# A change to a kernel

A Trainium2 kernel in raw Bass. Each change is traced through the code before it is run; then its result is given, and at the end why.

## The inputs

From the reference program:

~~~python
kernel_name = 'mk_perceiver_d2_seqx_r4_f9fba0'
~~~

The reference program's inputs, by name, type and shape:

~~~text
x: float32 [1, 256, 512]
ctx_2048: float32 [1, 4096, 512]
L0_xattn_Wq: float32 [512, 2048]
L0_xattn_Wk: float32 [512, 2048]
L0_xattn_Wv: float32 [512, 2048]
L0_xattn_Wo: float32 [2048, 512]
L0_attn_W_qkv: float32 [512, 1536]
L0_attn_W_out: float32 [512, 512]
L0_attn_b_out: float32 [512]
L0_ffn_W_up: float32 [512, 512]
L0_ffn_W_down: float32 [512, 512]
L0_ffn_W_gate: float32 [8, 512]
L0_ffn_W_expert: float32 [512, 512]
L1_xattn_W_qkv: float32 [1536, 512]
L1_xattn_W_o: float32 [512, 512]
L1_xattn_beta_q: float32 []
L1_xattn_beta_k: float32 []
L1_xattn_gate: float32 []
L1_xattn_log_tau: float32 []
L1_attn_W_qkv: float32 [512, 1536]
L1_attn_b_qkv: float32 [1536]
L1_attn_W_proj: float32 [512, 512]
L1_attn_b_proj: float32 [512]
L1_ffn_router_w: float32 [64, 512]
L1_ffn_w1: float32 [64, 192, 512]
L1_ffn_v1: float32 [64, 192, 512]
L1_ffn_w2: float32 [64, 192, 512]
~~~

## The kernel

This version passes the check below. Parts that the changes do not touch are left out, as marked.

~~~python
from contextlib import ExitStack
import numpy as np
import concourse.bass as bass
from concourse import mybir
F32 = mybir.dt.float32
F32R = mybir.dt.float32r
BF16 = mybir.dt.bfloat16
U32 = mybir.dt.uint32
ALU = mybir.AluOpType
ACT = mybir.ActivationFunctionType
AX = mybir.AxisListType
P = 128
T, D = 256, 512
TT, DT = T // P, D // P
# ... lines 15 to 32 left out
def matmuls(e, dst, terms):
    for n, (lhs, rhs) in enumerate(terms):
# ... lines 35 to 38 left out
class Steps:
    def __init__(self, sem):
        self.sem, self.count = sem, 0
    def done(self, instruction):
        self.count += 1
        instruction.then_inc(self.sem, 1)
    def wait(self, e):
        e.wait_ge(self.sem, self.count)
def build(nc, a, out):
    ctx = ExitStack()
    with ctx:
        def sems(names):
            return [ctx.enter_context(nc.semaphore(n)) for n in names.split()]
        def sb(name, shape, dt=F32, scope=ctx):
            return scope.enter_context(nc.sbuf_tensor(name, shape, dt))
        places = [0]
        def place(offset, *specs):
            places[0] += 1
            with ExitStack() as scope:
                if offset:
                    sb(f"gap{places[0]}", [P, offset // 4], F32, scope)
                return [sb(n, shape, dt, scope) for n, shape, dt in specs]
# ... lines 61 to 72 left out
        twin = ctx.enter_context(nc.psum_tensor("bank67", [P, 1024], F32))
        consts_set, = sems("consts_set")
        ln_var, ln_rstd, ln_xn, ln_turned, ln_xT, vector_step = sems("ln_var ln_rstd ln_xn ln_turned ln_xT vector_step")
        own = Steps(vector_step)
# ... lines 77 to 84 left out
        def norm_stats(e, n, i):
            own.done(e.bn_stats(stats[:, i, :], x[:, i, :]))
            own.wait(e)
            own.done(e.bn_aggr(meanvar[:, i, :], stats[:, i, :]))
            own.wait(e)
            e.tensor_scalar(vareps[:, i:i + 1], meanvar[:, i, 1:2], EPS, None, ALU.add).then_inc(ln_var, 1)
        def norm_apply(e, n, i, xn):
            e.wait_ge(ln_rstd, TT * n + i + 1)
            e.tensor_scalar(xn[:, i, :], x[:, i, :], meanvar[:, i, 0:1], rstd[:, i:i + 1], ALU.subtract, ALU.mult).then_inc(ln_xn, 1)
# ... lines 94 to 99 left out
        def stay_awake(e, bank, count):
            for _ in range(count):
                e.matmul(bank[:, 0:P], ident[:], ident[:], start=True, stop=True)
# ... lines 103 to 166 left out
        qo_value = {which: 16 * (n + 1) for n, which in enumerate(qo_order)}
        landing = {0: (0, 16), 1: (1, 16), 2: (2, 16), 3: (0, 32), 4: (2, 32), 5: (0, 48), 6: (2, 48), 7: (0, 64)}
        CTX_HALVES = (slice(0, DT // 2), slice(DT // 2, DT))
        def chunk(j):
            return slice(j * CH, (j + 1) * CH)
# ... lines 172 to 178 left out
        def of_chunk(j, m=None):
            return slice(j * CT, (j + 1) * CT) if m is None else slice(j * CT + m * CT // 2, j * CT + (m + 1) * CT // 2)
# ... lines 181 to 209 left out
        def half_place(i):
            g, k = divmod(i, 2 * DT)
            return g + 2, k // 2, slice(k % 2 * HALF, (k % 2 + 1) * HALF)
        def halves_done(i):
            return 1 + DT + i
        WV_HALVES = (slice(0, DT // 2), slice(DT // 2, DT))
# ... lines 216 to 324 left out
        def tensor_cross(e):
# ... lines 326 to 334 left out
            def project_k(h, j):
# ... lines 336 to 343 left out
                for c in range(DT):
# ... lines 345 to 347 left out
                    for m, (l, r) in enumerate(three):
                        t = e.matmul(banks[b][:], l, r, start=(c == 0 and m == 0), stop=(c == DT - 1 and m == 2))
                t.then_inc(k_projected, 1)
            def scores(h, j):
# ... lines 352 to 358 left out
                for i in range(CT):
                    kk = slice(i * P, (i + 1) * P)
                    t = matmuls(e, twin[:, i * T:(i + 1) * T], three_pass([((hi[:, kk], lo[:, kk]), (q_hi[:], q_lo[:]))]))
                t.then_inc(scored, 1)
            def project_v(u):
                g, kt = divmod(u, KVT)
                j, kk = kt // CT, slice(kt % CT * P, (kt % CT + 1) * P)
# ... lines 366 to 368 left out
                for c in range(DT):
# ... lines 370 to 374 left out
                    for m, (l, r) in enumerate(three):
# ... lines 376 to 409 left out
            def finish_head(h):
                e.wait_ge(o_moved, h + 1)
                if h < XH - 1:
                    columns_of_sums(h, slice(0, P))
# ... lines 414 to 420 left out
                if h == XH - 1:
                    columns_of_sums(h, slice(0, 1))
            e.wait_ge(consts_set, IDENT_SET)
            stay_awake(e, banks[0], 17)
# ... lines 425 to 469 left out
            stay_awake(e, banks[K_BANK], 6)
# ... lines 471 to 473 left out
        def scalar_cross(e):
# ... lines 475 to 490 left out
            def round_q(h):
# ... lines 492 to 494 left out
                e.activation(q_hi[:], banks[Q_BANK][:, 0:T], ACT.Copy, scale=Q_SCALE).then_inc(q_rounded, 1)
            def round_ctx(j):
                b, value = landing[j]
                for n, cs in enumerate(CTX_HALVES if j == 0 else (slice(0, DT),)):
# ... lines 499 to 634 left out
        def vector_cross(e):
# ... lines 636 to 648 left out
            def split_q(h):
                e.wait_ge(q_rounded, h + 1)
                e.scalar_tensor_tensor(q_lo[:], banks[Q_BANK][:, 0:T], Q_SCALE, q_hi[:].bitcast(F32),
                                       ALU.mult, ALU.subtract).then_inc(q_split, 1)
            def split_ctx(j):
                b, _ = landing[j]
                for n, cs in enumerate(CTX_HALVES if j == 0 else (slice(0, DT),)):
# ... lines 656 to 663 left out
            def keep_max(h, j):
# ... lines 665 to 671 left out
                else:
                    for two in (Sj[:, 0:2], Sj[:, 2:4]):
                        own.wait(e)
                        own.done(e.tensor_tensor(mx[:], mx[:], two, ALU.max))
                if j == NCH - 1:
                    own.wait(e)
# ... lines 678 to 681 left out
                    e.tensor_reduce(mxr[:], mx[:].rearrange("p a t -> p t a"), AX.X, ALU.max).then_inc(max_folded, 1)
            def keep_last_max():
                own.wait(e)
                e.wait_ge(max_ready, XH - 1)
                own.done(e.tensor_reduce(mxr[:], mx[:].rearrange("p a t -> p t a"), AX.X, ALU.max))
                own.wait(e)
                e.wait_ge(scored, NH)
                own.done(e.tensor_reduce(mx[:, 0, :], twin[:].rearrange("p (a t) -> p t a", t=T), AX.X, ALU.max))
                own.wait(e)
# ... lines 691 to 699 left out
            def sum_e(h, j):
# ... lines 701 to 707 left out
                else:
                    for m, two in enumerate((Sj[:, 0:2], Sj[:, 2:4])):
# ... lines 710 to 723 left out
            def move_o(h):
# ... lines 725 to 727 left out
                e.tensor_reduce(oT[:], banks[O_BANK][:].rearrange("p (a t) -> p t a", t=T), AX.X, ALU.add).then_inc(o_moved, 1)
            def fold_sum(h):
# ... lines 730 to 732 left out
                e.tensor_reduce(esum_t[:], esum[:].rearrange("p a t -> p t a"), AX.X, ALU.add).then_inc(sum_folded, 1)
# ... lines 734 to 738 left out
            def add_tile(h, i):
                e.wait_ge(y_projected, h + 1)
                e.wait_ge(sum_inverted, h + 1)
                e.scalar_tensor_tensor(x[:, i, :], banks[Y_BANKS[i]][:], small[:, i:i + 1], x[:, i, :],
                                       ALU.mult, ALU.add).then_inc(x_added, 1)
# ... lines 744 to 851 left out
            own.done(e.tensor_scalar(ones_r[:], ident[:], 0.0, 1.0, ALU.mult, ALU.add))
            own.wait(e)
# ... lines 854 to 932 left out
        def att_memory(tag):
            return place(
                WORK, (f"{tag}w_qkv", [P, 3, DT, D], F32), (f"{tag}w_out", [P, DT, D], F32), (f"{tag}b_out", [P, D], F32),
                (f"{tag}b_qk", [P, 8], F32), (f"{tag}b_v", [P, D], F32), (f"{tag}xn", [P, TT, D], F32),
                (f"{tag}qkT", [P, 8, T], F32), (f"{tag}v", [P, TT, D], F32), (f"{tag}q8", [P, 4, T], BF16), (f"{tag}k8", [P, 4, T], BF16),
                (f"{tag}v8", [P, TT, D], F32), (f"{tag}eT", [P, RING, TT * T], F32), (f"{tag}inv", [P, T], F32),
                (f"{tag}mx", [P, 2, TT, SHG], F32), (f"{tag}rest", [P, TT, SHG], F32), (f"{tag}sc", [P, 32], F32))
        att_mem = (att_memory("l0_"), att_memory("l1_"))
        w_gate, w_router = place(WORK + 82 * KB, ("w_gate", [P, DT, NE0], F32), ("w_router", [P, DT, E], F32))
        negs, negsT, ones_bf, ident_bf, ones_32 = place(
            WORK + 82 * KB + 4 * (DT * NE0 + DT * E), ("negs", [P, 2, TT, P], BF16), ("negsT", [P, 2, T], BF16),
            ("ones_bf", [P, P], BF16), ("ident_bf", [P, P], BF16), ("ones_32", [P, SHD], F32))
        att_w_in = sems("att_wq_in att_wk_in att_wv_in")
        att_wout_in, att_b_in = sems("att_wout_in att_b_in")
        ATT_B, ATT_W = (16, 64), (16, 48)
        qk_projected, qk_moved, av_projected, av_moved = sems("qk_projected qk_moved av_projected av_moved")
        mag_found, mag_max, quant_scaled, quant_mag, quant_val, quant_done = sems(
            "mag_found mag_max quant_scaled quant_mag quant_val quant_done")
        as_done, as_max, as_negs, as_turned, as_moved, as_doneT, as_raised, as_summed, as_weighed, ao_moved = sems(
            "as_done as_max as_negs as_turned as_moved as_doneT as_raised as_summed as_weighed ao_moved")
        att_out, att_added = sems("att_out att_added")
        W_BANK = twin[:, D:2 * D]
        def row_bank(r):
            return banks[r % 3][:]
        def turned_bank(r):
            return banks[3 + r][:] if r < 3 else twin[:, 0:D]
        def sum_bank(f):
            return W_BANK[:, T:2 * T] if f < 2 else banks[(0, 5)[f - 2]][:, 0:T]
        def value_bank(f):
            return W_BANK[:, 0:T] if f < 3 else banks[4][:, 0:T]
        def qk_bank(k, n):
            return banks[n][:] if k == 0 or n in (0, 2) else (banks[3][:], twin[:, 0:D])[n // 2]
        def v_bank(k, i):
            return banks[4 + i][:] if k == 0 or i == 0 else W_BANK
        OUT_OF = (banks[2], banks[1])
        QK_ORDER = ((1, 3, 5, 7), (1, 5, 3, 7))
        def head_rows(r):
            return slice(SHD * r, SHD * (r + 1))
        def project_qk(e, k, features, lo, hi):
            w = att_mem[k][0]
            for f in features:
                if f % 4 == 0:
                    e.wait_ge(att_w_in[f // 4], ATT_W[k])
                t = matmuls(e, qk_bank(k, f // 2)[:, f % 2 * T + lo:f % 2 * T + hi],
                            [(w[:, f // 4, c, f % 4 * P:(f % 4 + 1) * P], xT[:, c, lo:hi]) for c in range(DT)])
                if f % 2 and hi == T:
                    t.then_inc(qk_projected, 1)
        def project_values(e, k, i):
            w = att_mem[k][0]
            e.wait_ge(att_w_in[2], ATT_W[k])
            e.wait_ge(ln_xT, TT * (1 if k == 0 else 4) + i + 1)
            matmuls(e, v_bank(k, i), [(xT[:, c, i * P:(i + 1) * P], w[:, 2, c, :]) for c in range(DT)]).then_inc(av_projected, 1)
        def gpsimd_attention(e, k):
            e.memset(negs[:], 0.0).then_inc(consts_set, 1)
            if k == 0:
                e.memset(ones_bf[:], 1.0).then_inc(consts_set, 1)
                e.memset(ones_32[:], 1.0).then_inc(consts_set, 1)
                e.wait_ge(consts_set, IDENT_SET)
                e.tensor_copy(ident_bf[:], ident[:]).then_inc(consts_set, 1)
        def sync_attention(e, k):
            w, w_out, b_out, b_qk, b_v = att_mem[k][:5]
            tag = ("l0_", "l1_")[k]
            for n in range(3):
                if k == 0:
                    e.wait_ge(e_split, reached(TAIL + 2 * n + 1))
                else:
                    e.wait_ge(att_w_in[n], 32)
                    e.wait_ge(p_turns, NCH * (n // 2 + 1))
                e.dma_start(w[:, n], a[tag + "wqkv"][:, :, n * D:(n + 1) * D]).then_inc(att_w_in[n], 16)
            if k == 0:
                e.wait_ge(e_split, reached(NH - 1))
            e.dma_start(w_out[:], a[tag + "wout"]).then_inc(att_wout_in, 16)
            if k == 0:
                e.wait_ge(x_added, CROSS_DONE)
            e.dma_start(b_out[:], a[tag + "bout"].partition_broadcast(P)).then_inc(att_b_in, 16)
            if k == 1:
                e.dma_start(b_qk[:], a["l1_bqk"]).then_inc(att_b_in, 16)
                e.dma_start(b_v[:], a["l1_bv"].partition_broadcast(P)).then_inc(att_b_in, 16)
        def tensor_attention(e, k):
            w, w_out, _, _, _, xn, qkT, v, q8, k8, v8, eT, _, _, _, _ = att_mem[k]
            qs, ks, vs = (q8, k8, v8) if k == 0 else (qkT[:, 0:4, :], qkT[:, 4:8, :], v)
            base = SH * k
            def scores(f, heads):
                if heads[0]:
# ... lines 1017 to 1022 stand in the diff
                        t = e.matmul(row_bank(r)[:, n * T:(n + 1) * T], qs[rows, f, n * P:(n + 1) * P], ks[rows, f, :], start=True, stop=True)
                t.then_inc(as_done, 1)
            def turn_maxima(f):
                if f:
                    e.wait_ge(as_raised, base + SHG * (f - 1) + 1)
                elif k:
                    e.wait_ge(qk_moved, 4 * k + 3)
                e.wait_ge(as_negs, 4 * k + f + 1)
                for n in range(TT):
                    t = e.matmul(turned_bank(0)[:, n * P:(n + 1) * P], negs[:, f % 2, n, :], ident_bf[:], start=True, stop=True)
                t.then_inc(as_turned, 1)
            def scores_turned(f):
                e.wait_ge(as_moved, 4 * k + f + 1)
                if f:
                    e.wait_ge(as_raised, base + SHG * f)
                elif k:
                    e.wait_ge(qk_moved, 4 * (k + 1))
                for kt in range(TT):
                    for r in range(SHG):
                        rows = head_rows(r)
                        e.matmul(turned_bank(r)[:, kt * T:(kt + 1) * T], ks[rows, f, kt * P:(kt + 1) * P], qs[rows, f, :],
                                 start=True, stop=False)
                    for r in range(SHG):
                        three = slice(SHD * r, SHD * r + 3)
                        t = e.matmul(turned_bank(r)[:, kt * T:(kt + 1) * T], ones_bf[three, :], negsT[three, f % 2, :],
                                     start=False, stop=True)
                t.then_inc(as_doneT, 1)
            def weigh_group(f):
# ... lines 1051 to 1057 stand in the diff
                    e.wait_ge(ao_moved, 4 * k + 1)
                if f == 2:
                    e.wait_ge(as_max, base + SH)
                for kt in range(TT):
                    for r in range(SHG):
                        t = e.matmul(sum_bank(f)[head_rows(r)], ones_32[:], eT[:, (SHG * f + r) % RING, kt * T:(kt + 1) * T],
                                     start=(kt == 0), stop=(kt == TT - 1))
                t.then_inc(as_summed, 1)
                if f == 2:
                    e.wait_ge(ao_moved, 4 * k + 2)
                for kt in range(TT):
                    for r in range(SHG):
                        h = SHG * f + r
                        t = e.matmul(value_bank(f)[head_rows(r)], vs[:, kt, h * SHD:(h + 1) * SHD], eT[:, h % RING, kt * T:(kt + 1) * T],
                                     start=(kt == 0), stop=(kt == TT - 1))
                t.then_inc(as_weighed, 1)
            def project_out(i, c):
                e.wait_ge(ao_moved, 4 * k + c + 1)
                t = e.matmul(OUT_OF[i][:], xT[:, c, i * P:(i + 1) * P], w_out[:, c, :], start=(c == 0), stop=(c == DT - 1))
                if c == DT - 1:
                    t.then_inc(att_out, 1)
            if k == 0:
                stay_awake(e, banks[0], 12)
                norm_turn(e, 1, 0, xn, banks[0])
                stay_awake(e, banks[3], 2)
                e.wait_ge(ln_xT, TT + 1)
                project_qk(e, k, (0, 1), 0, P)
                norm_turn(e, 1, 1, xn, banks[2])
                project_qk(e, k, (2, 3), 0, P)
# ... lines 1087 to 1094 stand in the diff
                e.wait_ge(ln_xT, TT * 5)
# ... lines 1096 to 1105 stand in the diff
                e.wait_ge(qk_moved, 4 * k + 2)
                scores(0, (0, 1, 2))
                project_qk(e, k, (6,), P, T)
                scores(0, (3,))
                project_qk(e, k, (7,), P, T)
            for f in range(4):
                if f + 1 < 4:
                    if f + 1 == 2 and k:
                        e.wait_ge(qk_moved, 4 * (k + 1))
                    if f < 2 and k == 0:
                        stay_awake(e, W_BANK, (7, 2)[f])
                    scores(f + 1, (0, 1, 2))
                else:
                    e.wait_ge(as_max, base + SH)
                    e.wait_ge(att_wout_in, 16 * (k + 1))
                if f == 1 and k == 0:
                    stay_awake(e, W_BANK, 2)
                turn_maxima(f)
                if f < 2 and k == 0:
                    stay_awake(e, W_BANK, 3 - f)
                if f == 3:
                    project_out(0, 0)
                scores_turned(f)
                if f == 1 and k == 0:
                    stay_awake(e, W_BANK, 7)
                elif f == 2 and k == 0:
                    e.wait_ge(ao_moved, 1)
                    stay_awake(e, W_BANK, 3)
                if f + 1 < 4:
                    scores(f + 1, (3,))
                if f == 0 and k:
                    project_values(e, k, 1)
                if f:
                    weigh_group(f - 1)
            project_out(1, 0)
            weigh_group(3)
            project_out(0, 1)
            project_out(0, 2)
            project_out(0, 3)
# ... lines 1145 to 1150 stand in the diff
        def scalar_attention(e, k):
# ... lines 1152 to 1165 stand in the diff
                    t = e.copy(qkT[:, f - 1:f + 1, :].rearrange("p a t -> p (a t)"), qk_bank(k, f // 2))
                else:
                    for g in (f - 1, f):
                        t = e.activation(qkT[:, g, :], qk_bank(k, f // 2)[:, (g % 2) * T:(g % 2 + 1) * T], ACT.Identity, bias=b_qk[:, g:g + 1])
                t.then_inc(qk_moved, 1)
            def move_maxima(f):
                e.wait_ge(as_turned, 4 * k + f + 1)
                if f >= 2:
                    e.wait_ge(as_doneT, 4 * k + f - 1)
                e.copy(negsT[:, f % 2, :], turned_bank(0)[:, 0:T]).then_inc(as_moved, 1)
            def raise_head(f, r):
                h = SHG * f + r
                if r == 0:
                    e.wait_ge(as_doneT, 4 * k + f + 1)
# ... lines 1180 to 1186 stand in the diff
                for i in range(TT):
                    norm_move(e, 1, i, banks[2 * i][:])
            else:
                norm_move(e, 4, 1, av_bank(1))
                e.wait_ge(att_b_in, ATT_B[1])
            for f in QK_ORDER[k][0:2]:
                move_qk(f)
            if k == 0:
                scale_to_e4m3(0)
            for f in QK_ORDER[k][2:4]:
                move_qk(f)
            if k == 0:
                scale_to_e4m3(1)
# ... lines 1200 to 1219 stand in the diff
                own.wait(e)
# ... lines 1221 to 1233 stand in the diff
                e.scalar_tensor_tensor(o, m, 1.5 * 2.0 ** 14, t, ALU.max, ALU.subtract).then_inc(quant_done, 1)
            def maxima(f, heads):
                e.wait_ge(as_done, 2 * (4 * k + f) + (2 if heads[0] else 1))
                if f >= 2 and not heads[0]:
                    e.wait_ge(as_negs, 4 * k + f - 1)
                for r in heads:
                    e.tensor_reduce(mx[:, f % 2, :, r], row_bank(r).rearrange("p (n t) -> p n t", n=TT), AX.X, ALU.max).then_inc(as_max, 1)
            def split_maxima(f):
                parts = negs[:, f % 2].rearrange("p n (r c) -> p n r c", c=SHD)
                if f >= 2:
                    e.wait_ge(as_turned, 4 * k + f - 1)
                e.wait_ge(as_max, SH * k + SHG * (f + 1))
                own.done(e.tensor_scalar(parts[:, :, :, 0], mx[:, f % 2], -1.0, None, ALU.mult))
                own.wait(e)
                own.done(e.scalar_tensor_tensor(rest[:], mx[:, f % 2], -1.0, parts[:, :, :, 0], ALU.mult, ALU.subtract))
                own.wait(e)
                own.done(e.tensor_copy(parts[:, :, :, 1], rest[:]))
                own.wait(e)
                e.tensor_tensor(parts[:, :, :, 2], rest[:], parts[:, :, :, 1], ALU.subtract).then_inc(as_negs, 1)
            def normalise(f):
                e.wait_ge(as_summed, 4 * k + f + 1)
                if f < 2:
                    e.wait_ge(as_weighed, 4 * k + f + 1)
                if f:
                    e.wait_ge(ao_moved, 4 * k + f)
                own.done(e.reciprocal(inv[:], sum_bank(f)))
                own.wait(e)
                e.wait_ge(as_weighed, 4 * k + f + 1)
                e.scalar_tensor_tensor(xT[:, f, :], value_bank(f), sc[:, 5:6] if k == 0 else 1.0, inv[:],
                                       ALU.mult, ALU.mult).then_inc(ao_moved, 1)
            def add_v_bias(i):
                e.wait_ge(av_projected, TT * k + i + 1)
                e.tensor_tensor(v[:, i, :], v_bank(k, i), b_v[:], ALU.add).then_inc(av_moved, 1)
# ... lines 1267 to 1299 stand in the diff
            if k == 0:
                e.wait_ge(att_b_in, ATT_B[0])
            for i in range(TT):
                own.done(e.tensor_tensor(x[:, i, :], x[:, i, :], b_out[:], ALU.add))
            normalise(2)
            normalise(3)
            own.wait(e)
            n_norm, xn_next = ((2, xn3), (5, xn6))[k]
            for i in range(TT):
                n = TT * k + i
                e.wait_ge(att_out, n + 1)
                e.tensor_tensor(x[:, i, :], OUT_OF[i][:], x[:, i, :], ALU.add).then_inc(att_added, 1)
                e.wait_ge(att_added, n + 1)
                norm_stats(e, n_norm, i)
                norm_apply(e, n_norm, i, xn_next)
        def gpsimd_quantise(e):
            sc = att_mem[0][-1]
            for n in range(3):
                e.wait_ge(mag_found, n + 1)
                e.partition_all_reduce(sc[:, n:n + 1], sc[:, 10 + n:11 + n], P, bass.bass_isa.ReduceOp.max).then_inc(mag_max, 1)
        w_up, w_down, w_exp, _, hT, xn3, g3 = place(
            WORK, ("w_up", [P, DT, D], F32), ("w_down", [P, DT, D], F32), ("w_exp", [P, DT, D], F32),
            ("gap_wout", [P, DT * D + 2 * D + 8], F32),
            ("hT", [P, DT, T], F32), ("xn3", [P, TT, D], F32), ("g3", [P, 64], F32))
        landed = {"w_up": (wk_in, 16 * XH + 16), "w_down": (wv_in, 16 * (halves_done(2 * DT * (QUADS - 2)) + 1)), "w_exp": (wqo_in, 16 * len(qo_order) + 16),
                  "w_gate": (x_in, 32), "w_q4": (att_w_in[0], 32), "w_o4": (att_w_in[1], 32), "scalars": (att_w_in[2], 32),
                  "router": (x_in, 48)}
        up_ready, up_moved, gate_ready, gate_best, gate_neg, gate_raised = sems(
            "up_ready up_moved gate_ready gate_best gate_neg gate_raised")
        exp_ready, exp_added, down_ready, ffn_added = sems("exp_ready exp_added down_ready ffn_added")
        def sync_ffn(e):
            e.wait_ge(av_projected, TT)
            e.dma_start(w_up[:], a["w_up"]).then_inc(wk_in, 16)
            e.dma_start(w_down[:], a["w_down"]).then_inc(wv_in, 16)
            e.dma_start(w_exp[:], a["w_exp"]).then_inc(wqo_in, 16)
            e.dma_start(w_gate[:], a["w_gate"]).then_inc(x_in, 16)
        EXP_BANKS = (5, 3)
        def tensor_ffn(e):
            def gate(i):
                e.wait_ge(*landed["w_gate"])
                if i:
                    e.wait_ge(gate_best, i)
                matmuls(e, banks[2][:, 0:NE0], [(xT[:, c, i * P:(i + 1) * P], w_gate[:, c, :]) for c in range(DT)]).then_inc(gate_ready, 1)
            def expert(i):
                e.wait_ge(*landed["w_exp"])
                matmuls(e, banks[EXP_BANKS[i]][:], [(xT[:, c, i * P:(i + 1) * P], w_exp[:, c, :]) for c in range(DT)]).then_inc(exp_ready, 1)
            def down(i):
                e.wait_ge(*landed["w_down"])
                if i:
                    e.wait_ge(ffn_added, i)
                matmuls(e, banks[4][:], [(hT[:, c, i * P:(i + 1) * P], w_down[:, c, :]) for c in range(DT)]).then_inc(down_ready, 1)
            norm_turn(e, 2, 0, xn3, banks[0])
            stay_awake(e, banks[4], 2)
            e.wait_ge(ln_xT, TT * 2 + 1)
            gate(0)
            expert(0)
            norm_turn(e, 2, 1, xn3, banks[1])
            stay_awake(e, banks[4], 2)
            e.wait_ge(ln_xT, TT * 3)
            e.wait_ge(*landed["w_up"])
            for f in range(DT):
                t = matmuls(e, banks[f // 2][:, f % 2 * T:(f % 2 + 1) * T],
                            [(w_up[:, c, f * P:(f + 1) * P], xT[:, c, :]) for c in range(DT)])
                if f % 2:
                    t.then_inc(up_ready, 1)
            gate(1)
            e.wait_ge(up_moved, DT // 2)
            down(0)
            expert(1)
            down(1)
        def scalar_ffn(e):
            def weights(i):
                o = 32 * i
                e.wait_ge(gate_neg, i + 1)
                e.activation(g3[:, o + 10:o + 12], g3[:, o:o + 2], ACT.Exp, bias=g3[:, o + 8:o + 9],
                             accum_out=g3[:, o + 12:o + 13]).then_inc(gate_raised, 1)
            norm_move(e, 2, 0, banks[0][:])
            norm_move(e, 2, 1, banks[1][:])
            weights(0)
            for f in range(1, DT, 2):
# ... lines 1380 to 1382 left out
        def vector_ffn(e):
            def weights(i):
# ... lines 1385 to 1388 left out
                e.tensor_scalar(g3[:, o + 8:o + 9], g3[:, o:o + 1], -1.0, None, ALU.mult).then_inc(gate_neg, 1)
                e.wait_ge(gate_raised, i + 1)
                own.done(e.reciprocal(g3[:, o + 13:o + 14], g3[:, o + 12:o + 13]))
                own.wait(e)
                own.done(e.tensor_scalar(g3[:, o + 14:o + 16], g3[:, o + 10:o + 12], g3[:, o + 13:o + 14], None, ALU.mult))
                own.wait(e)
                own.done(e.tensor_reduce(g3[:, o + 16:o + 17], g3[:, o + 14:o + 16], AX.X, ALU.add))
                own.wait(e)
            def add_expert(i):
                e.wait_ge(exp_ready, i + 1)
                e.scalar_tensor_tensor(x[:, i, :], banks[EXP_BANKS[i]][:], g3[:, 32 * i + 16:32 * i + 17], x[:, i, :],
                                       ALU.mult, ALU.add).then_inc(exp_added, 1)
# ... lines 1401 to 1442 left out
        def strided(n):
            first = n // BPC * CH + n % BPC
            return slice(first, n // BPC * CH + CH, BPC)
        def quarter(n):
            return slice(n * NKV // QUARTERS, (n + 1) * NKV // QUARTERS)
# ... lines 1448 to 1461 left out
        def tensor_memory(e):
            def score_tile(i):
                tok = slice(i * P, (i + 1) * P)
# ... lines 1465 to 1502 left out
            def project_q4(i):
                tok = slice(i * P, (i + 1) * P)
# ... lines 1505 to 1510 left out
            stay_awake(e, twin, 2)
            project_q4(0)
            norm_turn(e, 3, 1, xn4, banks[1])
            stay_awake(e, banks[score4_bank(0)], 4)
# ... lines 1515 to 1534 left out
            project_values(e, 1, 0)
        def scalar_memory(e):
            def store(i, j):
# ... lines 1538 to 1541 left out
                e.activation(S1[:, i, chunk(j)], banks[score4_bank(n)][:], ACT.Copy, scale=col4(12)).then_inc(m_stored, 1)
# ... lines 1543 to 1558 left out
            def round_q4(i):
                tok = slice(i * P, (i + 1) * P)
# ... lines 1561 to 1563 left out
            e.activation(col4(4), col4(2), ACT.Exp, scale=-1.0).then_inc(coef_raised, 1)
# ... lines 1565 to 1586 left out
        def vector_memory(e):
            def split_q4(i):
                tok = slice(i * P, (i + 1) * P)
# ... lines 1590 to 1615 left out
            def best_of_tile(i):
                e.wait_ge(m_kept, NCH * (i + 1))
                own.done(e.tensor_reduce(best(i, 10), cand[:, i, :].rearrange("p (n k) -> p n k", k=8)[:, :, 7], AX.X, ALU.max))
                for r in range(ROUNDS):
                    own.wait(e)
                    own.done(e.max(best(i, 0, 8), cand[:, i, :]))
                    own.wait(e)
                    if r == 0:
                        e.tensor_scalar(best(i, 8), best(i, 0), -1.0, None, ALU.mult).then_inc(best_max, 1)
# ... lines 1625 to 1630 left out
                own.wait(e)
                own.done(e.tensor_copy(flags[0:1, i:i + 1], best(i, 12)[0:1, :]))
                own.wait(e)
# ... lines 1634 to 1636 left out
            def mask_tile(i):
                for n in range(QUARTERS):
                    e.wait_ge(p_raised, QUARTERS * i + n + 1)
                    e.scalar_tensor_tensor(S1[:, i, quarter(n)], S1[:, i, quarter(n)], best(i, 9), ex4[:, quarter(n)], ALU.is_ge, ALU.mult,
                                           accum_out=sums4[:, i, n:n + 1]).then_inc(p_kept, 1)
                e.wait_ge(p_kept, QUARTERS * (i + 1))
                own.done(e.tensor_reduce(best(i, 14), sums4[:, i, :], AX.X, ALU.add))
                own.wait(e)
                e.reciprocal(best(i, 15), best(i, 14)).then_inc(p_inverted, 1)
            def av_tile(i):
                e.wait_ge(m_weighed, i + 1)
                e.wait_ge(p_inverted, i + 1)
                e.tensor_scalar(av[:, i, :], banks[4 + i][:], best(i, 15), None, ALU.mult).then_inc(av_ready, 1)
# ... lines 1650 to 1661 left out
        def find_coefficient(e):
            e.wait_ge(coef_raised, 1)
            own.done(e.tensor_scalar(col4(6), col4(4), 1.0, None, ALU.add))
            own.wait(e)
            own.done(e.reciprocal(col4(7), col4(6)))
            own.wait(e)
            own.done(e.tensor_scalar(col4(8), col4(7), -1.0, 1.0, ALU.mult, ALU.add))
            own.wait(e)
            own.done(e.tensor_tensor(col4(9), col4(8), col4(1), ALU.mult))
            own.wait(e)
            own.done(e.scalar_tensor_tensor(col4(10), col4(7), col4(0), col4(9), ALU.mult, ALU.add))
            own.wait(e)
            own.done(e.tensor_scalar(col4(11), col4(10), float(D) ** -0.5, None, ALU.mult))
            own.wait(e)
            e.wait_ge(coef_raised, 2)
            e.tensor_tensor(col4(12), col4(11), col4(5), ALU.mult).then_inc(coef_ready, 1)
# ... lines 1678 to 1705 left out
        VALUES_IN = [max(value for _, sem, value in map(v_ring, range(NH)) if sem is v_in[n]) for n in range(N_ROWS)]
# ... lines 1707 to 1717 left out
        halves = (slice(0, P // 2), slice(P // 2, P))
# ... lines 1719 to 1727 left out
        def gpsimd_slots(e):
# ... lines 1729 to 1734 left out
            for n, rows in enumerate(halves):
# ... lines 1736 to 1759 left out
        def sync_moe(e):
# ... lines 1761 to 1766 left out
            for s, rows in enumerate(halves):
                e.dma_start(slot_all[rows, 0:FIRST], by_half[s, 0:FIRST].unsqueeze(0).to_broadcast([P // 2, FIRST, T])).then_inc(slots_in, 16)
            e.wait_ge(slots_in, 32)
            for s, rows in enumerate(halves):
# ... lines 1771 to 1778 left out
        def tensor_moe(e):
            def gather(c):
                if c == 0:
                    e.wait_ge(xn_split, 1)
                cols = slice(c * P, (c + 1) * P)
                for i in range(TT):
                    if c == 0:
                        e.wait_ge(sel_made, i + 1)
                    for part in (xn_hi, xn_lo):
                        t = e.matmul(gather_bank(c), part[:, i, cols], sel[:, 0, i, :], start=(i == 0 and part is xn_hi),
                                     stop=(i == TT - 1 and part is xn_lo))
                t.then_inc(gathered, 1)
            def find_gates(g):
# ... lines 1792 to 1801 left out
                for n in range(GROUP):
                    pair = slice(n * P, (n + 1) * P)
# ... lines 1804 to 1812 left out
            def up(p):
# ... lines 1814 to 1819 left out
                for c in range(DT):
                    if p == 0:
                        e.wait_ge(xg_moved, c + 1)
                    for s, rows in enumerate(halves):
# ... lines 1824 to 1837 left out
            def down(q):
# ... lines 1839 to 1843 left out
                for n in range(2):
                    for s, rows in enumerate(halves):
                        e.matmul(banks[Y_BANK[n]][rows], hidT[:, n * P + s * P // 2:n * P + (s + 1) * P // 2],
                                 ring_of[n][:, W2 + s * D:W2 + (s + 1) * D], start=True, stop=False)
                for s, rows in enumerate(halves):
                    for n, rest in enumerate(halves):
# ... lines 1850 to 1852 left out
            def spread_out(p):
                e.wait_ge(y_split, p + 1)
                e.wait_ge(selT_made, p + 1)
                for i in range(TT):
                    for part in (y_hi, y_lo):
                        t = e.matmul(banks[OUT_BANKS[i]][:], selT[:, p % 2, i * P:(i + 1) * P], part[:, p % 2, :],
                                     start=(p == 0 and part is y_hi), stop=(p == PAIRS - 1 and part is y_lo))
# ... lines 1860 to 1863 left out
            for i in range(TT):
                stay_awake(e, banks[5], 2 + i)
                norm_turn(e, 5, i, xn6, banks[i])
                stay_awake(e, banks[4], 2)
# ... lines 1868 to 1871 left out
            stay_awake(e, banks[0], 5)
# ... lines 1873 to 1875 left out
            stay_awake(e, GATHER_B, 2)
# ... lines 1877 to 1959 left out
        def vector_moe(e):
            def make_sel(g):
# ... lines 1962 to 1965 left out
                experts = slice(EPP * GROUP * g, EPP * GROUP * (g + 1))
# ... lines 1967 to 1970 left out
            def move_gates(g):
# ... lines 1972 to 1978 left out
                for s, rows in enumerate(halves):
                    e.tensor_reduce(gs[rows, g % 2, :], found[rows, :, s:2 * EPP:EPP], AX.X, ALU.add).then_inc(gates_moved, 1)
# ... lines 1981 to 1989 left out
            def make_hid(p):
# ... lines 1991 to 1998 left out
                e.scalar_tensor_tensor(h[:, main:main + P], up_b[:, FF:FF + P], gs[:, g % 2, n:n + 1], sa[:, p % 2, 0:P],
                                       ALU.mult, ALU.mult).then_inc(hid_made, 1)
                e.scalar_tensor_tensor(h[:, rest:rest + REST], up_b[:, FF + P:2 * FF], gs[:, g % 2, n:n + 1], sa[:, p % 2, P:FF],
                                       ALU.mult, ALU.mult).then_inc(hid_made, 1)
# ... lines 2003 to 2018 left out
            own.wait(e)
            for i in range(TT):
                own.done(e.match_replace(left[:, i, :], route(i, 8, 16), logit[:, i, :], -3.0e38))
                e.tensor_scalar(route(i, 0), route(i, 8), -1.0, None, ALU.mult).then_inc(route_best, 1)
            own.wait(e)
# ... lines 2024 to 2026 left out
            e.scalar_tensor_tensor(slot[:].rearrange("p i n -> p (i n)"), banks[0][:, 0:TT * E], 1.0,
                                   mask[:].rearrange("p i n -> p (i n)"), ALU.add, ALU.mult).then_inc(slot_made, 1)
# ... lines 2029 to 2033 left out
            for i in range(TT):
                e.wait_ge(route_raised, i + 1)
                own.done(e.scalar_tensor_tensor(gate_w[:, i, :], raised6[:, i, :], 1.0, mask[:, i, :], ALU.mult, ALU.mult,
                                                accum_out=route(i, 1)))
                own.wait(e)
                own.done(e.reciprocal(route(i, 2), route(i, 1)))
                own.wait(e)
                high, low_part = gate_parts[:, i, :, 0:EPP], gate_parts[:, i, :, EPP:2 * EPP]
                gates = gate_w[:, i, :].rearrange("p (n s) -> p n s", s=EPP)
                own.done(e.tensor_scalar(high, gates, route(i, 2), None, ALU.mult))
                own.wait(e)
                e.scalar_tensor_tensor(low_part, gates, route(i, 2), high.bitcast(F32), ALU.mult, ALU.subtract).then_inc(route_gate, 1)
# ... lines 2046 to 2119 left out
def kernel(**inputs):
# ... lines 2121 to 2146 left out
    for name, v in laid.items():
        v = np.ascontiguousarray(v)
        arrays[f"in_{name}"] = v
        aps[name] = nc.dram_tensor(f"in_{name}", v.shape, mybir.dt.from_np(v.dtype), kind="ExternalInput").ap()
# ... lines 2151 to 2154 left out
~~~

## The check

Each version is built for the chip and then run in the instruction-level simulator with its race detector on. The run must end, and the outputs must be finite and agree with the reference within bounds. A version can fail by a data race, a semaphore race, a deadlock, NaN or inf, wrong values, a read of memory that it has not written, or a refusal by the build. The simulator fills memory that was never written with NaN and refuses most reads of bytes that still belong to an earlier tile. The race detector takes semaphore waits and drains, with what follows from them, as order. Queue order serves between TensorE's matmuls and transposes, except in the row-tile case below; on another engine it does not order a compute instruction's write after an earlier compute instruction's read, whatever the distance. It also counts as data races, when nothing orders them, two engines on one PSUM bank and 32-partition quadrant, reads included; two matmuls from different row tiles of one tiling mode into one bank and quadrant; and two Pool instructions in which different Q7 cores both read or both write the same 16 partitions, the cores being counted from each operand's start partition. A wait on an engine's compute instruction covers its earlier compute instructions. Most reads of SBUF or PSUM bytes last written under another tensor's name are refused, padding included.

## Change 1, to the kernel above

~~~diff
--- before.py
+++ after.py
@@ -1017,6 +1017,8 @@
                     e.wait_ge(as_max, base + SHG * f + 1)
                 elif f:
                     e.wait_ge(as_max, base + SHG * f)
+                if f == 1 and k == 0:
+                    e.wait_ge(quant_done, rounded(1, 1))
                 for n in range(TT):
                     for r in heads:
                         rows = head_rows(r)
@@ -1051,7 +1053,7 @@
                 e.wait_ge(as_raised, base + SHG * (f + 1))
                 if f == 0:
                     if k == 0:
-                        e.wait_ge(quant_done, 3)
+                        e.wait_ge(quant_done, rounded(2, 0))
                     else:
                         e.wait_ge(av_moved, TT * (k + 1))
                 if f == 1:
@@ -1087,8 +1089,7 @@
                 e.wait_ge(ln_xT, TT * 2)
                 project_qk(e, k, range(4), P, T)
                 project_qk(e, k, range(4, 8), 0, T)
-                for i in range(TT):
-                    project_values(e, k, i)
+                project_values(e, k, 0)
             else:
                 norm_turn(e, 4, 1, xn, av_bank(1))
                 stay_awake(e, banks[1], 2)
@@ -1096,10 +1097,10 @@
                 project_qk(e, k, (0, 1, 4, 5, 2, 3), P, T)
             e.wait_ge(consts_set, ATT_SET[k])
             if k == 0:
-                stay_awake(e, W_BANK, 8)
-                e.wait_ge(quant_done, 2)
+                stay_awake(e, W_BANK, 6)
+                e.wait_ge(quant_done, rounded(1, 0))
                 scores(0, (0, 1, 2))
-                stay_awake(e, W_BANK, 3)
+                project_values(e, k, 1)
                 scores(0, (3,))
                 e.wait_ge(av_moved, TT)
             else:
@@ -1145,6 +1146,9 @@
             project_out(1, 1)
             project_out(1, 2)
             project_out(1, 3)
+        PIECES = ((slice(0, 4),), (slice(0, 1), slice(1, 4)), (slice(0, TT),))
+        def rounded(n, piece):
+            return sum(map(len, PIECES[:n])) + piece + 1
         def att_mags(k):
             xn, eT = att_mem[k][5], att_mem[k][11]
             return eT[:, RING - 2:RING, :].rearrange("p a b -> p (a b)"), xn[:].rearrange("p i d -> p (i d)")
@@ -1152,14 +1156,15 @@
             _, _, _, b_qk, _, _, qkT, v, _, _, _, eT, _, _, _, sc = att_mem[k]
             tensors = (qkT[:, 0:4, :], qkT[:, 4:8, :], v[:])
             def scale_to_e4m3(n):
-                t = tensors[n]
-                m = att_mags(k)[n % 2].rearrange("p (a b) -> p a b", a=t.shape[1])
                 e.wait_ge(quant_scaled, n + 1)
                 if n == 2:
-                    e.wait_ge(quant_done, 1)
-                e.activation(m, t, ACT.Copy, scale=sc[:, 22 + n:23 + n]).then_inc(quant_mag, 1)
-                e.wait_ge(quant_mag, n + 1)
-                e.activation(t, t, ACT.Copy, scale=sc[:, 6 + n:7 + n]).then_inc(quant_val, 1)
+                    e.wait_ge(quant_done, rounded(0, 0))
+                for piece, part in enumerate(PIECES[n]):
+                    t = tensors[n][:, part]
+                    m = att_mags(k)[n % 2].rearrange("p (a b) -> p a b", a=tensors[n].shape[1])[:, part]
+                    e.activation(m, t, ACT.Copy, scale=sc[:, 22 + n:23 + n]).then_inc(quant_mag, 1)
+                    e.wait_ge(quant_mag, rounded(n, piece))
+                    e.activation(t, t, ACT.Copy, scale=sc[:, 6 + n:7 + n]).then_inc(quant_val, 1)
             def move_qk(f):
                 e.wait_ge(qk_projected, 4 * k + QK_ORDER[k].index(f) + 1)
                 if k == 0:
@@ -1180,7 +1185,7 @@
                     if f >= 2:
                         e.wait_ge(as_weighed, 4 * k + f - 1)
                 if k == 0 and h == RING - 2:
-                    e.wait_ge(quant_done, 3)
+                    e.wait_ge(quant_done, rounded(2, 0))
                 e.activation(eT[:, h % RING, :], turned_bank(r), ACT.Exp,
                              scale=sc[:, 9:10] if k == 0 else A_SCALE).then_inc(as_raised, 1)
             if k == 0:
@@ -1200,20 +1205,26 @@
                 for i in range(TT):
                     e.wait_ge(av_projected, i + 1)
                     e.copy(v[:, i, :], v_bank(k, i)).then_inc(av_moved, 1)
-                scale_to_e4m3(2)
             for f in range(4):
                 move_maxima(f)
                 for r in range(SHG):
                     raise_head(f, r)
+                if f == 0 and k == 0:
+                    scale_to_e4m3(2)
         def vector_attention(e, k):
             _, _, b_out, _, b_v, xn, qkT, v, q8, k8, v8, _, inv, mx, rest, sc = att_mem[k]
             tensors = (qkT[:, 0:4, :], qkT[:, 4:8, :], v[:])
             def largest(n):
-                if n < 2:
-                    e.wait_ge(qk_moved, 2 * n + 2)
-                else:
-                    e.wait_ge(av_moved, TT)
-                e.tensor_reduce(sc[:, 10 + n:11 + n], tensors[n], AX.XY, ALU.max, apply_absolute_value=True).then_inc(mag_found, 1)
+                for m in range(2):
+                    if n < 2:
+                        e.wait_ge(qk_moved, 2 * n + m + 1)
+                        part = tensors[n][:, 2 * m:2 * m + 2]
+                    else:
+                        e.wait_ge(av_moved, m + 1)
+                        part = tensors[n][:, m:m + 1]
+                    own.done(e.tensor_reduce(sc[:, 13 + m:14 + m], part, AX.XY, ALU.max, apply_absolute_value=True))
+                own.wait(e)
+                e.tensor_tensor(sc[:, 10 + n:11 + n], sc[:, 13:14], sc[:, 14:15], ALU.max).then_inc(mag_found, 1)
             def scales(n):
                 e.wait_ge(mag_max, n + 1)
                 own.done(e.tensor_scalar(sc[:, 3 + n:4 + n], sc[:, n:n + 1], 1.0 / 448.0, None, ALU.mult))
@@ -1221,13 +1232,14 @@
                 own.done(e.reciprocal(sc[:, 6 + n:7 + n], sc[:, 3 + n:4 + n]))
                 own.wait(e)
                 e.tensor_scalar(sc[:, 22 + n:23 + n], sc[:, 6 + n:7 + n], 2.0 ** 20, None, ALU.mult).then_inc(quant_scaled, 1)
-            def round_to_e4m3(n, o):
-                t = tensors[n]
-                m = att_mags(k)[n % 2].rearrange("p (a b) -> p a b", a=t.shape[1])
-                e.wait_ge(quant_mag, n + 1)
+            def round_to_e4m3(n, piece, whole_o):
+                part = PIECES[n][piece]
+                t, o = tensors[n][:, part], whole_o[:, part]
+                m = att_mags(k)[n % 2].rearrange("p (a b) -> p a b", a=tensors[n].shape[1])[:, part]
+                e.wait_ge(quant_mag, rounded(n, piece))
                 own.done(e.tensor_scalar(m.bitcast(U32), m.bitcast(U32), 0x7F800000, 0x00400000,
                                          ALU.bitwise_and, ALU.bitwise_or))
-                e.wait_ge(quant_val, n + 1)
+                e.wait_ge(quant_val, rounded(n, piece))
                 own.wait(e)
                 own.done(e.scalar_tensor_tensor(t, m, 1.5 * 2.0 ** 14, t, ALU.max, ALU.add))
                 own.wait(e)
@@ -1267,33 +1279,35 @@
             if k == 0:
                 largest(0)
                 scales(0)
-                round_to_e4m3(0, q8[:])
+                round_to_e4m3(0, 0, q8)
                 largest(1)
                 scales(1)
                 own.done(e.tensor_tensor(sc[:, 9:10], sc[:, 3:4], sc[:, 4:5], ALU.mult))
                 own.wait(e)
                 own.done(e.tensor_scalar(sc[:, 9:10], sc[:, 9:10], A_SCALE, None, ALU.mult))
-                round_to_e4m3(1, k8[:])
-                largest(2)
+                for piece in range(2):
+                    round_to_e4m3(1, piece, k8)
             else:
                 e.wait_ge(att_b_in, ATT_B[1])
                 add_v_bias(0)
             e.wait_ge(consts_set, ATT_SET[k])
             maxima(0, (0, 1, 2))
-            if k == 0:
-                scales(2)
-                own.wait(e)
-                own.done(e.tensor_scalar(sc[:, 5:6], sc[:, 5:6], -1.0, None, ALU.mult))
             maxima(0, (3,))
             split_maxima(0)
+            if k == 0:
+                largest(2)
             for f in range(1, 4):
                 if f == 3:
                     normalise(0)
                 maxima(f, (0, 1, 2))
+                if f == 1 and k == 0:
+                    scales(2)
+                    own.wait(e)
+                    own.done(e.tensor_scalar(sc[:, 5:6], sc[:, 5:6], -1.0, None, ALU.mult))
                 maxima(f, (3,))
                 split_maxima(f)
                 if f == 1 and k == 0:
-                    round_to_e4m3(2, v8[:])
+                    round_to_e4m3(2, 0, v8)
                 if f == 1 and k:
                     add_v_bias(1)
             normalise(1)
~~~

### Trace

**Step 1. Hunks in order.**
- `scores`: for f == 1, k == 0 a wait `quant_done >= rounded(1, 1)` is added.
- `weigh_group`: `quant_done` 3 becomes `rounded(2, 0)`.
- Tensor prologue, k == 0: only `project_values(e, k, 0)` stays there (banks[4]); `project_values(e, k, 1)` (banks[5]) moves between `scores(0, (0, 1, 2))` and `scores(0, (3,))`, replacing a `stay_awake`. Another `stay_awake` shrinks from 8 to 6, and the wait of 2 becomes `rounded(1, 0)`.
- New `PIECES` and `rounded`.
- `scale_to_e4m3`: loops over pieces, with `quant_mag` and `quant_val` counted per piece.
- `raise_head`: the wait at h == RING - 2 is renumbered.
- Scalar: `scale_to_e4m3(2)` moves after the raises of group 0.
- `largest`: two partial reductions into sc[:, 13] and sc[:, 14], then a max into sc[:, 10+n].
- `round_to_e4m3`: per piece, slices of q8/k8/v8.
- Vector body: `largest(2)` after `split_maxima(0)`; `scales(2)` and the sign flip of sc[:, 5] inside f == 1.

**Step 2. Do the counts agree?** `PIECES` has lengths 1, 2, 1. So rounded(0,0)=1, (1,0)=2, (1,1)=3, (2,0)=4. `round_to_e4m3` increments `quant_done` in the order q, k piece 0, k piece 1, v: 1, 2, 3, 4. Scalar increments `quant_mag` and `quant_val` once per piece in the same order. Each semaphore has one printed incrementing engine, so no wait can be met by a foreign increment. Both names are locals of `build`, used when the bodies run; where those calls stand is left out.

**Step 3. Is k8 ready for each reader?** Piece 0 is k8[:, 0], piece 1 is k8[:, 1:4]. `scores(0, ...)` and `scores_turned(0)` read `ks[rows, 0, ...]`, ready at `quant_done` 2. `scores(1, ...)` reads index 1 and waits for 3. Groups 2 and 3 come later on the same waiting queue, so 3 covers them. q8 was complete at count 1.

**Step 4. Can the piecewise quantisation race with itself?** For n = 1, scalar writes m piece 0, waits `quant_mag` 2, then rescales t piece 0 in place. Vector waits `quant_mag` 2 before masking m, and `quant_val` 2 before writing t. Meanwhile scalar may write m and t at 1:4, disjoint from 0:1. The m slice comes from the full view (`a=tensors[n].shape[1]`, then `[:, part]`), so the offsets match. For n = 0 and n = 2 both use eT slots RING-2 and RING-1; `quant_done >= rounded(0, 0)` is waited on before n = 2 writes. Operand shapes are [P,1,256], [P,3,256] or [P,2,512], equal among each instruction's operands, in SBUF.

**Step 5. Is `largest` ordered?** `QK_ORDER[0]` is (1, 3, 5, 7), so `qk_moved` 1, 2, 3, 4 mean features 0-1, 2-3, 4-5, 6-7. For n = 0 the waits are 1 and 2 with parts 0:2 and 2:4; for n = 1 they are 3 and 4. For v they are `av_moved` 1 and 2 with rows 0 and 1. `own.wait(e)` follows both reductions before the max.

Does the next `largest` overwrite sc[:, 13:15] while the earlier max still reads them? Vector queue order does not settle that. The max increments `mag_found`; gpsimd waits on it and increments `mag_max`; `scales(n)` on vector waits `mag_max, n + 1`. `scales(0)` stands before `largest(1)`, and `scales(1)` before `largest(2)`, so the chain orders the overwrite. Printed columns in use are 0 to 12 and 22 to 24, so 13 and 14 are free, and both are written before being read.

**Step 6. The moved projection's banks.** `v_bank(0, 1)` is banks[5]. The scores use banks 0, 1, 2, then 0 for head 3. Scalar may be copying banks[4] while PE writes banks[5]: different banks. Scalar reads banks[5] only after `av_projected` 2. The next PE writers of banks[4] and banks[5] are `scores_turned(0)`, after `e.wait_ge(av_moved, TT)`.

Does losing the `stay_awake` expose a row-tile conflict between heads 0 and 3 in banks[0]? `scores(0, (3,))` waits `as_max >= 1`, vector's completed read of head 0, which itself followed `as_done` 1. That closes both the row-tile pair and the read. The earlier scalar reads of banks 0 to 2 precede `qk_moved` 4, which precedes `scales(1)` and `quant_done` 2.

**Step 7. Inputs of the later projection.** xT is next written by `normalise(0)`, behind `as_summed`, which PE increments after the projection. The weights under w_qkv are overwritten by `sync_ffn`, which waits `av_projected, TT`, now incremented by this very later matmul. A wait on it covers the earlier PE reads as well.

**Step 8. Deadlock hunt.**
- PE waits `quant_done` 2; vector needs only scalar's `scale_to_e4m3(1)`, which precedes the v copies. Scalar then waits `av_projected` 2, which PE gives after `scores(0, (0,1,2))`.
- Vector runs maxima(0), `split_maxima(0)`, then `largest(2)`, which needs `av_moved` 2. PE's `scores(0, (3,))` needs only `as_max` 1, given before that.
- PE, f = 0: scores(1, 0-2) gives `as_done` 3; turn_maxima(0) and scores_turned(0) give `as_doneT` 1; scores(1, 3) needs `as_max` 5, from maxima(1, 0-2), which precedes `scales(2)`.
- Vector `scales(2)` needs `mag_max` 3, which gpsimd gives after `mag_found` 3. It raises `quant_scaled` 3, while scalar finishes group 0 and runs scale(2).
- Vector maxima(1, 3) and split_maxima(1) need `as_done` 4. Then round(2) needs scalar's `quant_mag` and `quant_val` 4, and scalar needs nothing further from vector.
- PE, f = 1: scores(2, 0-2) needs `as_max` 8, turn needs `as_negs` 2, scores_turned(1) needs `as_moved` 2, which scalar gives after scale(2). scores(2, 3) needs `as_max` 9, after round(2). weigh_group(0) then needs `quant_done` 4. No cycle.

**Step 9. eT slots.** Would a raise of group 0 hit the `quant_done` 4 wait before scale(2)? RING's line is left out; `if f >= 2: e.wait_ge(as_weighed, 4 * k + f - 1)` is a reuse distance of two groups, hence 8 slots with SHG = 4. The guarded head is then 6, in group 1, after scale(2) is issued. Heads 0 to 3 use slots 0 to 3, clear of magnitude slots 6 and 7. Heads 4 and 5 are clear too, and head 6 waits for vector to finish with the buffer.

**Step 10. The sign flip and v8.** `scales(2)` writes sc[:, 5], reads it in the reciprocal under `own.done`, and `own.wait` precedes the in-place flip. `normalise` has its own `own.wait` before reading sc[:, 5:6]. v is rescaled after `quant_scaled` 3, which follows `largest(2)`'s reads; v8 is read after `quant_done` 4. The max of two partial maxima is exact, so the values stay the same.

**Step 11. Weighing.** No fault was found. The riskiest new access is the reuse of sc[:, 13:15], closed by `e.wait_ge(mag_max, n + 1)`; next is moved scale(2), closed by the head-6 wait. The remaining doubt is in the omitted constants and an XY reduction over a unit dimension. The forecast is that the version passes.

Verdict before the run: it passes the check (chance of passing: 88 in 100).

### Result

The version passed the check. It also gave the right result on a Trainium2 chip.

## Why change 1 passed

A near version failed with a data race:

~~~text
PsumBankConflict: PSUM bank conflict (core 0): Activation READ(bank0) and the earlier DVE READ(bank0) both use PSUM bank 0, partitions 0-31, and nothing orders them: the earlier instruction is DVE instruction #1155 and engine Activation is only synchronized with DVE instructions through #1154.
Prior Instruction I-11707 : DVE TensorReduce wait:S[qk_projected]>=1 out=[dt.float32@l0_sc_set+13:[[32, 128], [1, 1]]] in=[dt.float32@bank0_set:[[512, 128], [1, 512]]] op=AluOpType.max axis=AxisListType.X apply_absolute_value=True  update:S[vector_step]++1
[cut]
~~~

From that version to this one:

~~~diff
--- before.py
+++ after.py
@@ -1218,10 +1218,10 @@
                 for m in range(2):
                     if n < 2:
-                        e.wait_ge(qk_projected, 2 * n + m + 1)
-                        from_bank = qk_bank(0, 2 * n + m)
+                        e.wait_ge(qk_moved, 2 * n + m + 1)
+                        part = tensors[n][:, 2 * m:2 * m + 2]
                     else:
-                        e.wait_ge(av_projected, m + 1)
-                        from_bank = v_bank(0, m)
-                    own.done(e.tensor_reduce(sc[:, 13 + m:14 + m], from_bank, AX.X, ALU.max, apply_absolute_value=True))
+                        e.wait_ge(av_moved, m + 1)
+                        part = tensors[n][:, m:m + 1]
+                    own.done(e.tensor_reduce(sc[:, 13 + m:14 + m], part, AX.XY, ALU.max, apply_absolute_value=True))
                 own.wait(e)
                 e.tensor_tensor(sc[:, 10 + n:11 + n], sc[:, 13:14], sc[:, 14:15], ALU.max).then_inc(mag_found, 1)
~~~

The easiest place to break was the new split reduction in `largest`. Scalar's `move_qk` waits `qk_projected` and then copies the same projection bank into qkT. A Vector reduction that also started at `qk_projected` would read that bank beside the copy.

This version waits `e.wait_ge(qk_moved, 2 * n + m + 1)` and reduces `tensors[n][:, 2 * m:2 * m + 2]`, which is SBUF. For n = 0 the waits are 1 and 2, for n = 1 they are 3 and 4, matching `QK_ORDER[0]` = (1, 3, 5, 7). For v the waits are `av_moved` 1 and 2. The reduction therefore touches no PSUM bank.

The near version reduced `qk_bank(0, 2 * n + m)` after `qk_projected`. Its message shows the first such reduction: `S[qk_projected]>=1`, output at sc column 13, input bank0, against an Activation read of bank0. The Activation instruction is cut off; it is likely `move_qk(1)`'s `e.copy`.

The deciding rule stands in the message and in the Trainium skill's PSUM page: two engines on one bank and quadrant need an order, reads against reads included. The page measures wrong data from such reads on trn2; the near version has no chip run shown. Reuse of columns 13 and 14 is held by `e.wait_ge(mag_max, n + 1)`.

The trace in hindsight. The forecast was right. Step 5 decided it: it matched `qk_moved` 1 to 4 and `av_moved` 1 and 2 to the parts and closed the reuse of columns 13 and 14. It did not ask why the source is SBUF and not the bank, which is where the near version failed.

Step 8 is false in "vector needs only scalar's `scale_to_e4m3(1)`": `scales(1)` also waits `mag_max` 2 from gpsimd. That wait depends only on `mag_found` 2, so no cycle follows. Step 4's list of shapes is incomplete: `PIECES[0]` is `(slice(0, 4),)`, so for n = 0 the operands are [P,4,256]; they too match each other, so its conclusion stands.

Step 9's 8 slots rest on a left-out line, an inference from `as_weighed`. Step 2 left the place of the calls open. The passing build and run settle that `rounded` resolves in time and that the XY reduction over a unit dimension is accepted.

To carry over. When a reduction is split to start earlier on matmul output, check whether it reads the PSUM bank or the SBUF copy: with another engine copying that bank, even a read needs an order, so match each part's wait to the copy's semaphore.
